# A change to a kernel

A Trainium2 kernel in raw Bass. Each change is traced through the code before it is run; then its result is given, and at the end why.

## The inputs

From the reference program:

~~~python
kernel_name = 'mk_perceiver_d2_seqx_r4_0a54f1'
~~~

The reference program's inputs, by name, type and shape:

~~~text
x: float32 [2, 256, 256]
ctx_1024: float32 [2, 4096, 256]
mask_BxS2_bk1: bool [2, 4096]
L0_xattn_Wq: float32 [256, 256]
L0_xattn_Wk: float32 [256, 256]
L0_xattn_Wv: float32 [256, 256]
L0_xattn_Wo: float32 [256, 256]
L0_attn_W_qkv: float32 [256, 768]
L0_attn_u_qkv: float32 [768]
L0_attn_sigma_qkv: float32 [1]
L0_attn_W_proj: float32 [256, 256]
L0_attn_u_proj: float32 [256]
L0_attn_sigma_proj: float32 [1]
L0_ffn_P_w: float32 [64, 256]
L0_ffn_U1: float32 [12, 64]
L0_ffn_U2: float32 [12, 64]
L0_ffn_U3: float32 [12, 64]
L0_ffn_W1: float32 [12, 256, 256]
L0_ffn_W2: float32 [12, 256, 256]
L0_ffn_b2: float32 [12, 256]
L1_xattn_Wq: float32 [256, 1024]
L1_xattn_bq: float32 [1024]
L1_xattn_Wk: float32 [256, 1024]
L1_xattn_bk: float32 [1024]
L1_xattn_Wv: float32 [256, 1024]
L1_xattn_bv: float32 [1024]
L1_xattn_Wo: float32 [1024, 256]
L1_xattn_bo: float32 [256]
L1_xattn_ln_gamma: float32 [256]
L1_xattn_ln_beta: float32 [256]
L1_attn_Wq: float32 [256, 256]
L1_attn_Wk: float32 [256, 256]
L1_attn_Wv: float32 [256, 256]
L1_attn_Wo: float32 [256, 256]
L1_ffn_w_gate: float32 [768, 256]
L1_ffn_w_up: float32 [768, 256]
L1_ffn_w_down: float32 [256, 768]
~~~

## The kernel

This version passes the check below. Parts that the changes do not touch are left out, as marked.

~~~python
import concourse.bass as bass
from concourse import mybir
from contextlib import ExitStack
F32 = mybir.dt.float32
F16 = mybir.dt.float16
BF16 = mybir.dt.bfloat16
U8 = mybir.dt.uint8
ALU = mybir.AluOpType
ACT = mybir.ActivationFunctionType
AX = mybir.AxisListType
P = 128
B = 2
SQ = 256
NT = B * SQ // P
TOK = B * SQ
D = 256
KT = D // P
SK = 4096
# ... lines 19 to 21 left out
def hold(eng, sem, value, passed):
    eng.wait_ge(sem, value)
    eng.sem_inc(passed, 1)
class Chip:
    def __init__(self, nc, ctx):
        self.nc, self.ctx, self.sems = nc, ctx, []
        self.sem_scope = ctx.enter_context(ExitStack())
        self.s_all = self.psum("s_all", 2048)
        self.s_ps = [self.s_all[:, 0:1024], self.s_all[:, 1024:2048]]
        self.s_banks = [self.s_all[:, i * 512:(i + 1) * 512] for i in range(4)]
        self.a_all, self.o_all = self.psum("a_all", 1024), self.psum("o_all", 1024)
        self.a_ps = [self.a_all[:, 0:512], self.a_all[:, 512:1024]]
        self.o_ps = [self.o_all[:, 0:512], self.o_all[:, 512:1024]]
        self.banks = [self.a_ps[0][:, :], self.a_ps[1][:, :], self.o_ps[0][:, :], self.o_ps[1][:, :],
                      *self.s_banks]
        self.x = self.sb("x", [P, NT, D], F32)
        self.xn = self.sb("xn", [P, NT, D], F32)
        self.xnT = self.sb("xnT", [P, KT, TOK], F32)
        self.ident = self.sb("ident", [P, P], F32)
        self.ones = self.sb("ones", [P, P], F32)
        self.half = self.sb("half", [P, 8], F32)
    def psum(self, name, cols):
        return self.ctx.enter_context(self.nc.psum_tensor(name, [P, cols], F32))
    def sb(self, name, shape, dt, scope=None):
        return (scope or self.ctx).enter_context(self.nc.sbuf_tensor(name, shape, dt))
    def sem(self, name):
        self.sems.append(self.sem_scope.enter_context(self.nc.semaphore(name)))
        return self.sems[-1]
# ... lines 50 to 69 left out
def load_constants(chip, x_dram, query_weight, context):
    nc = chip.nc
    loaded, made = chip.sem("x_loaded"), chip.sem("const_made")
    with nc.Block() as block:
        @block.sync
        def _(sp):
            sp.dma_start(chip.x[:], x_dram.rearrange("(t p) d -> p t d", p=P)).then_inc(loaded, 16)
            query_weight.loads(sp)
            context.first_loads(sp)
            sp.wait_ge(loaded, 16)
        @block.gpsimd
        def _(pool):
            pool.memset(chip.ones[:], 1.0).then_inc(made, 1)
            pool.memset(chip.half[:], -0.5).then_inc(made, 1)
            pool.memset(chip.ident[:], 0.0).then_inc(made, 1)
# ... lines 85 to 91 stand in the diff
        mv = chip.sb(f"{tag}_mv", [P, NT, 2], F32, scope)
        ve = chip.sb(f"{tag}_ve", [P, NT], F32, scope)
        rs = chip.sb(f"{tag}_rs", [P, NT], F32, scope)
        stats, var, rstd, xn_done, tr, tr_out = (
            chip.sem(f"{tag}_{n}") for n in ("stats", "var", "rstd", "xn", "tr", "trout"))
        with nc.Block() as block:
            @block.sync
            def _(sp):
                for p in after:
                    p.loads(sp)
            @block.vector
            def _(dve):
                for t in range(NT):
                    dve.bn_stats(st[:, t, :], chip.x[:, t, :]).then_inc(stats, 1)
                dve.wait_ge(stats, NT)
                for t in range(NT):
                    dve.bn_aggr(mv[:, t, :], st[:, t, :]).then_inc(stats, 1)
                dve.wait_ge(stats, 2 * NT)
                dve.tensor_scalar(ve[:], mv[:, :, 1], 1e-5, None, ALU.add).then_inc(var, 1)
                dve.wait_ge(rstd, 1)
# ... lines 112 to 125 stand in the diff
                        last = pe.transpose(chip.a_ps[k][:, t * P:(t + 1) * P],
                                            chip.xn[:, t, k * P:(k + 1) * P], chip.ident[:])
# ... lines 128 to 133 stand in the diff
    def __init__(self, chip, tag, scope, dram):
        self.src = dram.rearrange("(k p) n -> p k n", p=P)
        self.w = chip.sb(f"{tag}_pw", list(self.src.shape), F32, scope)
        self.loaded = chip.sem(f"{tag}_pld")
    def loads(self, sp):
        sp.dma_start(self.w[:], self.src).then_inc(self.loaded, 16)
    def work(self, pool):
        pass
class Context:
    def __init__(self, chip, scope, ctxT, weights, bias_k):
        self.weights, self.bias_k = weights, bias_k
        self.wf = [chip.sb(f"wf{i}", [P, KT, NH * hd], F32, scope) for i, hd in enumerate((16, 16, 64, 64))]
        self.bk = chip.sb("bk", [P, NH * 64 // P], F32, scope)
        self.cf = [chip.sb(f"cf{j}", [P, KT, CH], F32, scope) for j in range(2)]
        self.ctx_v = ctxT.rearrange("(k p) t -> p k t", p=P)
        self.bk_loaded = chip.sem("bk_loaded")
        self.w_loaded, self.c_loaded = [chip.sem(f"w_loaded{i}") for i in range(4)], [chip.sem(f"c_loaded{j}") for j in range(2)]
# ... lines 151 to 157 left out
def project_context(chip, context, mask, mask_out, scratch, beside):
# ... lines 159 to 173 left out
    with ExitStack() as scope:
# ... lines 175 to 193 left out
        def halves(j, n):
            l, kind, m, s = tiles[n]
            bank = chip.banks[(j * NTILE + n) % NB]
# ... lines 197 to 202 left out
        with nc.Block() as block:
            @block.sync
            def _(sp):
# ... lines 206 to 208 left out
                def step(it, j, last):
                    if not last:
                        hold(sp, c_lo, it * 2 + (j + 1), passed)
                        sp.dma_start(cf[j][:], ctx_v[:, :, bass.ds(it * (2 * CH) + (2 + j) * CH, CH)]).then_inc(c_loaded[j], 16)
                    def split(l, kind):
                        n = max(n for n, tile in enumerate(tiles) if tile[:2] == (l, kind))
                        hold(sp, lo_done, tile_no(it, j, n + 1) + NB, passed)
                    for l in range(2):
                        kd = scratch[l][0].rearrange("h (m p) t -> h p m t", p=P)
                        split(l, "k")
                        for h in range(2):
                            sp.dma_start(kd[h, :, :, bass.ds(it * (2 * CH) + j * CH, CH)], kst[l][h][j][:]).then_inc(stage_free[j], 16)
                        vd = scratch[l][1].rearrange("h p c e -> p h c e")
                        split(l, "v")
                        sp.dma_start(vd[:, :, bass.ds(it * (2 * SUB) + j * SUB, SUB), :], vst[l][j][:]).then_inc(stage_free[j], 16)
                with sp.Fori(0, PAIRS - 1) as it:
                    for j in range(2):
                        step(it, j, False)
# ... lines 227 to 267 left out
            def _(act):
                for i in range(4):
                    act.wait_ge(context.w_loaded[i], 16)
                    act.activation(wh[i][:], wf[i][:], ACT.Copy).then_inc(w_hi, 1)
                    if i == 1:
                        act.wait_ge(c_loaded[0], 16)
                        act.activation(chi[0][:], cf[0][:], ACT.Copy).then_inc(c_hi, 1)
                act.wait_ge(context.bk_loaded, 16)
                def step(it, j, last):
                    act.wait_ge(stage_free[j], it * (OUTS * 16) + 16)
                    for n, (l, kind, m, s) in enumerate(tiles):
                        if n == NTILE // 2 and not last:
                            act.wait_ge(c_loaded[1 - j], it * 16 + 16 * (1 + j))
                            act.activation(chi[1 - j][:], cf[1 - j][:], ACT.Copy).then_inc(c_hi, 1)
                        act.wait_ge(tile_ready, tile_no(it, j, n + 1))
                        src, hi, _lo = halves(j, n)
                        if l == 1 and kind == "k":
                            act.activation(hi, src, ACT.Identity, bias=bk[:, m:m + 1]).then_inc(hi_done, 1)
# ... lines 286 to 293 left out
            def _(dve):
# ... lines 295 to 303 left out
                def step(it, j, last):
                    for n, (l, kind, m, s) in enumerate(tiles):
# ... lines 306 to 309 left out
                        src, hi, lo = halves(j, n)
# ... lines 311 to 320 left out
def project_queries(chip, tag, weight, hd, q_dram):
    nc = chip.nc
    MT = NH * hd // P
    with ExitStack() as scope:
# ... lines 325 to 328 left out
        with nc.Block() as block:
            @block.sync
            def _(sp):
                qd = q_dram.rearrange("h (m p) t -> h p m t", p=P)
# ... lines 333 to 357 left out
class SmallCrossBuffers:
    def __init__(self, chip, tag, scope, q_dram, k_dram, v_dram):
        self.q_dram, self.k_dram, self.v_dram = q_dram, k_dram, v_dram
        self.k = [chip.sb(f"{tag}_k{w}", [P, SK // 2], F16, scope) for w in range(4)]
        self.qa = [chip.sb(f"{tag}_qa{w}", [P, SQ], F16, scope) for w in range(4)]
        self.qb = [chip.sb(f"{tag}_qb{w}", [P, SQ], F16, scope) for w in range(4)]
        self.v = [chip.sb(f"{tag}_v{w}", [P, SK // P, 33], F16, scope) for w in range(4)]
        self.vf = [chip.sb(f"{tag}_vf{w}", [P, SK // P, 32], F32, scope) for w in range(4)]
        self.loaded = [chip.sem(f"{tag}_ld{w}") for w in range(4)]
        self.rows_in = [chip.sem(f"{tag}_rows{w}") for w in range(4)]
    def load_rows(self, eng, w, mask_rows, key_rows, q_rows):
        b, half = w // 2, SK // 2
# ... lines 370 to 374 left out
    def load(self, eng, it, w):
        b, j, half = w // 2, w % 2, SK // 2
# ... lines 377 to 386 left out
def cross_attention_small(chip, tag, buffers, att, mask_rows, key_rows, q_rows, fold, after=()):
# ... lines 388 to 396 left out
    with ExitStack() as scope:
        kbuf, qa, qb, v, vf, loaded, rows_in = (buffers.k, buffers.qa, buffers.qb, buffers.v, buffers.vf,
# ... lines 399 to 403 left out
        ident = chip.sb(f"{tag}_ident", [P, P], F16, scope)
# ... lines 405 to 413 left out
        o_copied, x_ready, x_done, rd_done = (chip.sem(f"{tag}_{n}") for n in ("oc", "xr", "xd", "rdd"))
# ... lines 415 to 471 left out
        with nc.Block() as block:
# ... lines 473 to 487 left out
            def _(pe):
# ... lines 489 to 500 left out
                def chunk(u, place, a, n):
                    w, qt, c, h = a[1], n // 8, n // 2 % 4, n % 2
                    if n == 0:
                        pe.wait_ge(preset[w], PRESETS)
                        pe.wait_ge(rows_in[w], 16 * ROWS)
                        pe.wait_ge(loaded[w], a[0] * (16 * NLOAD) + 16 * NLOAD)
                    r = slice(64 * h, 64 * h + 64)
                    pe.matmul(bank(place)[:], qa[w][r, qt * P:(qt + 1) * P], kbuf[w][r, c * 512:(c + 1) * 512],
                              start=True, stop=True).then_inc(chunk_ready, 1)
# ... lines 510 to 652 left out
class WideCrossBuffers:
    def __init__(self, chip, tag, scope, q_dram, k_dram, v_dram):
        self.q_dram, self.k_dram, self.v_dram = q_dram, k_dram, v_dram
        self.k = [[chip.sb(f"{tag}_k{w}{part}", [P, SK // 2], F16, scope) for part in range(2)] for w in range(4)]
        self.q = [[chip.sb(f"{tag}_q{w}{part}", [P, SQ], F16, scope) for part in range(2)] for w in range(4)]
        self.v = [chip.sb(f"{tag}_v{w}", [P, SK // P, 129], F16, scope) for w in range(4)]
        self.k_loaded = [chip.sem(f"{tag}_kld{w}") for w in range(4)]
        self.q_loaded = [chip.sem(f"{tag}_qld{w}") for w in range(4)]
        self.v_loaded = [chip.sem(f"{tag}_vld{w}") for w in range(4)]
        self.qh = chip.sb(f"{tag}_qh", [P, NH * 64 // P, TOK], F16, scope)
        self.ql = chip.sb(f"{tag}_ql", [P, NH * 64 // P, TOK], F16, scope)
        self.hi, self.lo = chip.sem(f"{tag}_qhd"), chip.sem(f"{tag}_qlod")
        self.first_written, self.written = chip.sem(f"{tag}_qw0"), chip.sem(f"{tag}_qw")
    def loads(self, sp):
        self.load_keys(sp, 0, 0)
    def load_keys(self, eng, it, w):
        b, head, half = w // 2, bass.ds(it * 128 + (w % 2) * 64, 64), SK // 2
        for part in range(2):
# ... lines 671 to 675 left out
        for part in range(2):
# ... lines 677 to 683 left out
def project_queries_wide(chip, tag, weight, bias_q, buffers):
    nc = chip.nc
    MT = NH * 64 // P
    with ExitStack() as scope:
        w, qh, ql = weight.w, buffers.qh, buffers.ql
        bq = chip.sb(f"{tag}_bq", [P, MT], F32, scope)
        loaded, ready, hi, lo = chip.sem(f"{tag}_ld"), chip.sem(f"{tag}_rdy"), buffers.hi, buffers.lo
        with nc.Block() as block:
            @block.sync
            def _(sp):
                sp.dma_start(bq[:], bias_q).then_inc(loaded, 16)
                qd = buffers.q_dram.rearrange("h (m p) t -> h p m t", p=P)
# ... lines 696 to 727 left out
def cross_attention_wide(chip, tag, buffers, att):
# ... lines 729 to 735 left out
    with ExitStack() as scope:
# ... lines 737 to 777 left out
        with nc.Block() as block:
            @block.sync
            def _(sp):
                def turn(a):
                    i = a[1] % 2
                    sp.wait_ge(nm_done, nth(a, 1, 1))
                    for h in range(2):
                        sp.dma_start(qm[i][64 * h:64 * h + 1, :], nm[i][:]).then_inc(qm_turned, 16)
# ... lines 786 to 791 left out
                qd = buffers.q_dram.rearrange("h (m p) t -> h p m t", p=P)
# ... lines 793 to 896 left out
            def _(act):
                def turn(a):
                    i = a[1] % 2
                    act.wait_ge(nm_done, nth(a, 1, 1))
                    for h in range(2):
                        act.dma_start(qm[i][64 * h:64 * h + 1, :], nm[i][:]).then_inc(qm_turned, 16)
                def scaled(a):
# ... lines 904 to 906 left out
                    for t in range(2):
                        act.activation(att[:, 2 * b + t, bass.ds(a[0] * (2 * hd) + (a[1] % 2) * hd, hd)], ov[i][:, t, :], ACT.Copy,
                                       scale=rd[i][:, t:t + 1]).then_inc(att_done, 1)
# ... lines 910 to 978 left out
def rows_project(chip, tag, src, dims, weight, finish, bias_in=None, after=()):
    nc = chip.nc
    K = dims // P
    with ExitStack() as scope:
# ... lines 983 to 985 left out
        bias_ld, tr, tr_out, ready, done = (chip.sem(f"{tag}_{n}") for n in ("bld", "tr", "trout", "rdy", "done"))
# ... lines 987 to 1035 left out
class NormRows:
    def __init__(self, chip, scope, bo, gamma, beta):
        self.chip, self.src = chip, (bo, gamma, beta)
        self.rows = [chip.sb(f"nr_row{i}", [P, D], F32, scope) for i in range(3)]
        self.residual = chip.sb("nr_residual", [P, NT, D], F32, scope)
        self.shifted = chip.sb("nr_shifted", [P, NT, D], F32, scope)
        self.loaded, self.made = chip.sem("nr_ld"), chip.sem("nr_made")
# ... lines 1043 to 1051 left out
def normed_output(chip, tag, acc, rows):
    nc = chip.nc
    with ExitStack() as scope:
        st = chip.sb(f"{tag}_st", [P, NT, 6], F32, scope)
# ... lines 1056 to 1058 left out
        step, var, rstd = (chip.sem(f"{tag}_{n}") for n in ("step", "var", "rstd"))
# ... lines 1060 to 1082 left out
class SpectralScale:
    def __init__(self, chip, tag, scope, w_dram, n, u_dram, sp_dram, out):
        self.chip, self.n, self.out = chip, n, out
        self.w_dram, self.u_dram, self.sp_dram = w_dram, u_dram, sp_dram
        self.w = chip.sb(f"{tag}_w", [P, KT, n], F32, scope)
        self.u = chip.sb(f"{tag}_u", [P, n], F32, scope)
        self.prm = chip.sb(f"{tag}_prm", [P, 1], F32, scope)
        self.wu = chip.sb(f"{tag}_wu", [P, KT, n], F32, scope)
        self.a = chip.sb(f"{tag}_a", [P, KT], F32, scope)
        self.q = chip.sb(f"{tag}_q", [P, 8], F32, scope)
        self.loaded, self.step = chip.sem(f"{tag}_ld"), chip.sem(f"{tag}_step")
# ... lines 1094 to 1097 left out
    def work(self, pool):
        w, u, wu, a, q, n = self.w, self.u, self.wu, self.a, self.q, self.n
        done = 0
        def link(ins):
            nonlocal done
            done += 1
            ins.then_inc(self.step, 1)
            pool.wait_ge(self.step, done)
# ... lines 1106 to 1132 left out
def self_attention(chip, tag, weights, att, beside, scale=None, mask=None, spread=None, scales=None):
# ... lines 1134 to 1139 left out
    with ExitStack() as scope:
# ... lines 1141 to 1144 left out
        ident = chip.sb(f"{tag}_ident", [P, P], F16, scope)
# ... lines 1146 to 1150 left out
        rc = [chip.sb(f"{tag}_rc{i}", [P, 2, 4], F32, scope) for i in range(2)]
# ... lines 1152 to 1166 left out
        with nc.Block() as block:
# ... lines 1168 to 1190 left out
            def _(pe):
# ... lines 1192 to 1235 left out
                def turn():
                    pe.wait_ge(nm_done, NS)
                    pe.wait_ge(lo_done, NQK)
                    for t in range(NT):
                        last = pe.matmul(pbank[2][:, t * P:(t + 1) * P], nm[:, t].rearrange("p j e -> p (j e)"), ident[:],
                                         start=(t == 0), stop=True, skip_group_check=True)
                    last.then_inc(turned, 1)
# ... lines 1243 to 1420 left out
class ExpertWeights:
    def __init__(self, chip, scope, w1T, w2T, pT, uT, b2):
        L, DA = 12, 64
        self.pw = chip.sb("ew_pw", [P, KT, DA], F32, scope)
        self.uw = chip.sb("ew_uw", [DA, 3 * L], F32, scope)
        self.bb = chip.sb("ew_bb", [L, D], F32, scope)
        self.router = ((self.pw[:], pT.rearrange("(k p) n -> p k n", p=P)), (self.uw[:], uT), (self.bb[:], b2))
        self.router_loaded = chip.sem("ew_rld")
        self.src = (w1T, w2T)
        self.ws = [chip.sb(f"ew{i}", [P, KT, 12 * D], F32, scope) for i in range(2)]
        self.hi = [chip.sb(f"ewh{i}", [P, KT, 12 * D], F16, scope) for i in range(2)]
        self.lo = [chip.sb(f"ewl{i}", [P, KT, 12 * D], F16, scope) for i in range(2)]
        self.loaded, self.split = chip.sem("ew_ld"), chip.sem("ew_split")
# ... lines 1434 to 1438 left out
    def pieces(self, i):
        step = 12 * D if i == 0 else 3 * D
# ... lines 1441 to 1443 left out
    def halve(self, pool, i):
        done = self.parts(0) if i else 0
# ... lines 1446 to 1454 left out
def experts(chip, tag, weights):
# ... lines 1456 to 1459 left out
    with ExitStack() as scope:
        pw, uw, bb, ld = weights.pw, weights.uw, weights.bb, weights.router_loaded
# ... lines 1462 to 1481 left out
        with nc.Block() as block:
# ... lines 1483 to 1545 left out
            def _(act):
                for k in range(KT):
                    act.activation(xh[0][:, k, :], chip.xnT[:, k, :], ACT.Copy).then_inc(xh_done, 1)
                act.wait_ge(address_ready, 1)
                act.activation(xa[:], chip.banks[0][0:DA, :], ACT.Copy).then_inc(address_copied, 1)
# ... lines 1551 to 1553 left out
                act.activation(c3T[:], chip.banks[0][0:L, :], ACT.Copy).then_inc(c3_copied, 1)
# ... lines 1555 to 1557 left out
                def hidden_high(t):
                    act.wait_ge(h_turned, t + 1)
                    act.activation(xh[1][:, :, t * P:(t + 1) * P], chip.banks[t][:, 0:D].rearrange("p (k t) -> p k t", k=KT),
                                   ACT.Copy).then_inc(hh_done, 1)
# ... lines 1562 to 1570 left out
            def _(dve):
                dve.memset(gt[:].rearrange("p c i j -> p c (i j)")[:, :, 0:L * L:L + 1], 0.0)
                for k in range(KT):
                    dve.wait_ge(xh_done, k + 1)
                    dve.tensor_tensor(xl[0][:, k, :], chip.xnT[:, k, :], xh[0][:, k, :], ALU.subtract).then_inc(xl_done, 1)
                dve.wait_ge(z_ready, 1)
                dve.tensor_copy(z[:].rearrange("p (r t) l -> p r t l", r=R),
                                chip.banks[1][:, 0:NC3 * L].rearrange("p (t r l) -> p r t l", r=R, l=L)).then_inc(z_done, 1)
                dve.wait_ge(z_done, 1)
                dve.tensor_reduce(mz[:], z[:], AX.X, ALU.max).then_inc(z_done, 1)
                dve.wait_ge(z_done, 2)
                dve.tensor_tensor(ez[:], z[:], mz[:].unsqueeze(2).to_broadcast([P, NC3, L]), ALU.subtract).then_inc(z_done, 1)
# ... lines 1583 to 1591 left out
                def rank(layer):
                    cs = columns(layer)
                    dve.wait_ge(compared, L * (layer + 1))
                    dve.tensor_reduce(rk[:, cs], gt[:, cs], AX.X, ALU.add).then_inc(weighed, 1)
                def weigh(layer):
                    cs, done = columns(layer), 5 * layer
                    n = cs.stop - cs.start
                    dve.wait_ge(weighed, done + 1)
                    dve.wait_ge(exp_done, 1)
                    dve.scalar_tensor_tensor(out=ez[:, cs], in0=rk[:, cs], scalar=2.5, in1=ez[:, cs], op0=ALU.is_lt,
                                             op1=ALU.mult).then_inc(weighed, 1)
                    dve.wait_ge(weighed, done + 2)
                    dve.tensor_reduce(mz[:, cs], ez[:, cs], AX.X, ALU.add).then_inc(weighed, 1)
                    dve.wait_ge(weighed, done + 3)
                    dve.reciprocal(mz[:, cs], mz[:, cs]).then_inc(weighed, 1)
                    dve.wait_ge(weighed, done + 4)
                    dve.tensor_tensor(cz[:, cs], ez[:, cs], mz[:, cs].unsqueeze(2).to_broadcast([P, n, L]), ALU.mult).then_inc(weighed, 1)
                def tile(i, n):
# ... lines 1610 to 1613 left out
                    for h in range(2):
                        src = chip.banks[4 + n % 4][:, h * D:(h + 1) * D]
                        c = cz[:, i * NT + t, 2 * e + h:2 * e + h + 1]
                        if i == 0 and e == 0 and h == 0:
                            dve.tensor_scalar(to, src, c, None, ALU.mult).then_inc(acc, 1)
                        else:
# ... lines 1620 to 1623 left out
                            dve.scalar_tensor_tensor(out=to, in0=src, scalar=c, in1=to, op0=ALU.mult, op1=ALU.add).then_inc(acc, 1)
                def hidden_low(t):
                    dve.wait_ge(hh_done, t + 1)
                    ts = slice(t * P, (t + 1) * P)
                    dve.tensor_tensor(xl[1][:, :, ts], chip.banks[t][:, 0:D].rearrange("p (k t) -> p k t", k=KT),
                                      xh[1][:, :, ts], ALU.subtract).then_inc(hl_done, 1)
# ... lines 1630 to 1634 left out
                for n in range(NTL):
# ... lines 1636 to 1643 left out
                    if n == 17:
                        dve.wait_ge(bias_ready, 1)
                        dve.tensor_tensor(chip.x[:], chip.o_all[:].rearrange("p (t d) -> p t d", t=NT), chip.x[:], ALU.add).then_inc(biased, 1)
# ... lines 1647 to 1651 left out
                    if n < 2:
                        hidden_low(2 + n)
                dve.wait_ge(acc, 4 * NTL)
MAGIC = 12582912.0
class DequantisedWeights:
    def __init__(self, chip, tag, scope, mats, outs):
        self.mats = mats
        F = 1536
        self.NBK = F // 32
# ... lines 1661 to 1667 stand in the diff
            o = rows // P
            wv = self.flat(i)
            for k in range(cols // P):
                for o0 in range(0, o, 4):
                    on = min(4, o - o0)
                    self.jobs.append((i, outs[i][:, k, o0 * P:(o0 + on) * P],
                                      [wv[:, o0 + a, k * P:(k + 1) * P] for a in range(on)]))
    def flat(self, i):
        return self.w[i][:].rearrange("p b e -> p (b e)").rearrange("p (o c) -> p o c", o=self.mats[i].shape[0] // P)
# ... lines 1677 to 1682 stand in the diff
        dve.tensor_reduce(s[:], w[:], AX.X, ALU.max, apply_absolute_value=True).then_inc(self.scaled, 1)
        dve.wait_ge(self.scaled, 3 * i + 1)
        dve.tensor_scalar(s[:], s[:], 1.0 / 7.0, 1e-12, ALU.mult, ALU.max).then_inc(self.scaled, 1)
        dve.wait_ge(self.scaled, 3 * i + 2)
        dve.reciprocal(r[:], s[:]).then_inc(self.scaled, 1)
    def work(self, pool):
        done = 0
        def link(ins):
            nonlocal done
            done += 1
            ins.then_inc(self.step, 1)
            pool.wait_ge(self.step, done)
        NBK = self.NBK
        for i in range(3):
            w, s, r = self.w[i], self.s[i], self.r[i]
            wide = lambda a: a[:].unsqueeze(2).to_broadcast([P, NBK, 32])
            pool.wait_ge(self.scaled, 3 * (i + 1))
            link(pool.tensor_tensor(w[:], w[:], wide(r), ALU.mult))
# ... lines 1701 to 1724 stand in the diff
                n = 0
# ... lines 1726 to 1822 stand in the diff
                for t in range(NT):
                    sp.wait_ge(out, t + 1)
                    sp.dma_start(ov[:, t, :], chip.x[:, t, :]).then_inc(stored, 16)
                sp.wait_ge(stored, 16 * NT)
def perceiver(nc, t, out):
    with ExitStack() as ctx:
        chip = Chip(nc, ctx)
        scratch = [(nc.dram_tensor(f"keys{l}", [2, NH * hd, B * SK], F16).ap(),
                    nc.dram_tensor(f"values{l}", [NH, P, B * SK // P, 1 + 2 * hd], F16).ap())
                   for l, hd in enumerate((16, 64))]
        queries = [nc.dram_tensor(f"queries{l}", [2, NH * hd, TOK], F16).ap() for l, hd in enumerate((16, 64))]
        mask_out = nc.dram_tensor("mask_rows", [B, SK], F16).ap()
        sc = chip.sb("sn", [P, 2], F32)
        with ExitStack() as scope:
            spectral = [SpectralScale(chip, "sq", scope, t["s0w"], 3 * D, t["s0u"], t["s0s"], sc[:, 0:1]),
                        SpectralScale(chip, "sp", scope, t["s0p"], D, t["s0pu"], t["s0ps"], sc[:, 1:2])]
            context = Context(chip, scope, t["ctxT"], [(t["a0k"], t["a0v"]), (t["a1k"], t["a1v"])], t["a1bk"])
            with ExitStack() as inner:
                wq = Prefetch(chip, "q0", inner, t["a0q"])
                load_constants(chip, t["x"], wq, context)
                layer_norm(chip, "ln0")
                project_queries(chip, "q0", wq, 16, queries[0])
            project_context(chip, context, t["mask"], mask_out, scratch, spectral)
        with ExitStack() as block0:
            wo = Prefetch(chip, "o0", block0, t["a0o"])
            weights = [Prefetch(chip, f"s0{n}", block0, t[f"s0{n}"]) for n in "qkv"]
            with ExitStack() as scope:
                att = chip.sb("att0", [P, NT, D], F32, scope)
                with ExitStack() as inner:
                    buffers = SmallCrossBuffers(chip, "x0", inner, queries[0], *scratch[0])
                    cross_attention_small(chip, "x0", buffers, att, mask_out, t["ones2"], t["qrows"], t["fold"], after=[wo, *weights])
                rows_project(chip, "o0", att, D, wo, add_to_x(chip))
            layer_norm(chip, "ln1")
            with ExitStack() as scope:
# ... lines 1857 to 1859 left out
                self_attention(chip, "s0", weights, att, [expert_weights, wo], scale=sc[:, 0:1], mask=t["causal"])
                def finish(dve, n, done):
                    dve.scalar_tensor_tensor(out=chip.x[:, n, :], in0=chip.banks[n][:, 0:D], scalar=sc[:, 1:2],
                                             in1=chip.x[:, n, :], op0=ALU.mult, op1=ALU.add).then_inc(done, 1)
                rows_project(chip, "o1", att, D, wo, finish)
                layer_norm(chip, "ln2")
                experts(chip, "moe", expert_weights)
        chip.recycle_semaphores()
        with ExitStack() as scope:
            acc = chip.sb("acc1", [P, NT, D], F32, scope)
            att = chip.sb("att2", [P, NT, NH * 64], F32, scope)
            with ExitStack() as inner:
                buffers = WideCrossBuffers(chip, "x1", inner, queries[1], *scratch[1])
                with ExitStack() as innermost:
                    wq = Prefetch(chip, "q1", innermost, t["a1q"])
                    layer_norm(chip, "ln3", after=[wq, buffers])
# ... lines 1876 to 1879 left out
            def finish(dve, n, done):
                if n == 0:
                    dve.wait_ge(rows.made, 2)
                dve.tensor_tensor(acc[:, n, :], chip.banks[n][:, 0:D], rows.residual[:, n, :], ALU.add).then_inc(done, 1)
            rows_project(chip, "o2", att, NH * 64, wo, finish, bias_in=t["a1bv"], after=[rows])
            normed_output(chip, "no", acc, rows)
        with ExitStack() as scope:
            weights = [Prefetch(chip, f"s1{n}", scope, t[f"s1{n}"]) for n in "qkv"]
            wo = Prefetch(chip, "o3", scope, t["s1o"])
            upT = chip.sb("upT", [P, KT, 768], F32, scope)
            gateT = chip.sb("gateT", [P, KT, 768], F32, scope)
            downT = chip.sb("downT", [P, 6, D], F32, scope)
            dequantised = DequantisedWeights(chip, "dq", scope, [t["f1u"], t["f1g"], t["f1d"]], [upT, gateT, downT])
            layer_norm(chip, "ln4", after=[*weights, wo])
            with ExitStack() as inner:
# ... lines 1895 to 1902 stand in the diff
    from concourse.bass_utils import run_bass_kernel_spmd
    def a(name):
        return np.asarray(inputs[name])
    def columns(name):
        return a(name).reshape(-1, P).T
    def pad_heads(w):
        out = np.zeros((w.shape[0], NH, 32), w.dtype)
        out[:, :, :16] = w.reshape(w.shape[0], NH, 16)
        return out.reshape(w.shape[0], NH * 32)
    spread = np.zeros((P, P), np.float32)
    for h in range(4):
        spread[32 * h:32 * h + 16, 32 * h + 16] = 1 / 15
# ... lines 1915 to 1919 left out
    host = {
        "x": a("x").reshape(TOK, D), "ctxT": a("ctx_1024").reshape(B * SK, D).T,
# ... lines 1922 to 1935 left out
        "s1o": a("L1_attn_Wo"), "spread": spread,
# ... lines 1937 to 1944 left out
    out = nc.dram_tensor("out_0", (TOK, D), F32, kind="ExternalOutput").ap()
# ... lines 1946 to 1948 left out
~~~

## The check

Each version is built for the chip and then run in the instruction-level simulator with its race detector on. The run must end, and the outputs must be finite and agree with the reference within bounds. A version can fail by a data race, a semaphore race, a deadlock, NaN or inf, wrong values, a read of memory that it has not written, or a refusal by the build. The simulator fills memory that was never written with NaN and refuses most reads of bytes that still belong to an earlier tile.

## Change 1, to the kernel above

~~~diff
--- before.py
+++ after.py
@@ -85,7 +85,7 @@
             pool.wait_ge(made, 3)
             pool.affine_select(out=chip.ident[:], in_=chip.ident[:], compare_op=ALU.not_equal, fill=1.0,
                                base=0, pattern=[[-1, P]], channel_multiplier=1).then_inc(made, 1)
-def layer_norm(chip, tag, after=()):
+def layer_norm(chip, tag, after=(), turned=None, scales=None):
     nc = chip.nc
     with ExitStack() as scope:
         st = chip.sb(f"{tag}_st", [P, NT, 6], F32, scope)
@@ -112,14 +112,22 @@
                 for t in range(NT):
                     dve.tensor_scalar(chip.xn[:, t, :], chip.x[:, t, :], mv[:, t, 0:1], rs[:, t:t + 1],
                                       ALU.subtract, ALU.mult).then_inc(xn_done, 1)
+                if scales is not None:
+                    dve.wait_ge(xn_done, NT)
+                    dve.tensor_reduce(scales.am[:, 0:1], chip.xn[:], AX.XY, ALU.max, apply_absolute_value=True).then_inc(scales.found, 1)
                 dve.wait_ge(tr, 1)
                 dve.tensor_copy(chip.xnT[:, 0, :], chip.a_ps[0][:]).then_inc(var, 1)
             @block.gpsimd
             def _(pool):
                 pool.wait_ge(var, 1)
                 pool.tensor_tensor(rs[:], ve[:], chip.half[:, 0:NT], ALU.pow).then_inc(rstd, 1)
+                if scales is not None:
+                    pool.partition_all_reduce(scales.idle[:], chip.half[:, 0:1], P, bass.bass_isa.ReduceOp.absmax)
+                    scales.over_rows(pool, 0)
             @block.tensor
             def _(pe):
+                if turned is not None:
+                    turned.turn(pe)
                 pe.wait_ge(xn_done, NT)
                 for k in range(KT):
                     for t in range(NT):
@@ -128,6 +136,8 @@
                     last.then_inc(tr, 1)
             @block.scalar
             def _(act):
+                if turned is not None:
+                    turned.keep(act)
                 act.wait_ge(tr, 2)
                 act.activation(chip.xnT[:, 1, :], chip.a_ps[1][:], ACT.Copy).then_inc(tr_out, 1)
 class Prefetch:
@@ -1661,7 +1671,8 @@
         self.w = [chip.sb(f"{tag}_w{i}", [P, self.NBK, 32], F32, scope) for i in range(3)]
         self.s = [chip.sb(f"{tag}_s{i}", [P, self.NBK], F32, scope) for i in range(3)]
         self.r = [chip.sb(f"{tag}_r{i}", [P, self.NBK], F32, scope) for i in range(3)]
-        self.loaded, self.step, self.scaled = (chip.sem(f"{tag}_{n}") for n in ("ld", "step", "scaled"))
+        self.chip = chip
+        self.loaded, self.step, self.scaled, self.tr, self.kept = (chip.sem(f"{tag}_{n}") for n in ("ld", "step", "scaled", "tr", "kept"))
         self.jobs = []
         for i in range(3):
             rows, cols = mats[i].shape
@@ -1677,6 +1688,17 @@
     def loads(self, sp):
         for i in range(3):
             sp.dma_start(self.flat(i), self.mats[i].rearrange("(o p) c -> p o c", p=P)).then_inc(self.loaded, 16)
+    def turn(self, pe):
+        for n, (_i, _dst, srcs) in enumerate(self.jobs):
+            if n >= 4:
+                pe.wait_ge(self.kept, n - 3)
+            for a, src in enumerate(srcs):
+                last = pe.transpose(self.chip.banks[4 + n % 4][:, a * P:(a + 1) * P], src, self.chip.ident[:])
+            last.then_inc(self.tr, 1)
+    def keep(self, act):
+        for n, (_i, dst, srcs) in enumerate(self.jobs):
+            act.wait_ge(self.tr, n + 1)
+            act.activation(dst, self.chip.banks[4 + n % 4][:, 0:len(srcs) * P], ACT.Copy).then_inc(self.kept, 1)
     def scales(self, dve, i):
         w, s, r = self.w[i], self.s[i], self.r[i]
         dve.wait_ge(self.loaded, 48)
@@ -1701,24 +1723,36 @@
             link(pool.tensor_scalar(w[:], w[:], MAGIC, MAGIC, ALU.add, ALU.subtract))
             link(pool.tensor_scalar(w[:], w[:], 7.0, -8.0, ALU.min, ALU.max))
             link(pool.tensor_tensor(w[:], w[:], wide(s), ALU.mult))
-def quantised_ffn(chip, tag, dequantised, upT, gateT, downT, out_dram):
+class FeedForwardScales:
+    def __init__(self, chip, tag, scope):
+        self.am, self.ar, self.sc, self.rc = (chip.sb(f"{tag}_{n}", [P, 5], F32, scope) for n in ("am", "ar", "sc", "rc"))
+        self.idle = chip.sb(f"{tag}_idle", [P, 1], F32, scope)
+        self.found, self.spread = chip.sem(f"{tag}_amd"), chip.sem(f"{tag}_ard")
+    def over_rows(self, pool, i):
+        pool.wait_ge(self.found, i + 1)
+        pool.partition_all_reduce(self.ar[:, i:i + 1], self.am[:, i:i + 1], P, bass.bass_isa.ReduceOp.absmax).then_inc(self.spread, 1)
+def quantised_ffn(chip, tag, scales, upT, gateT, downT, out_dram):
     nc = chip.nc
     I6 = 6
     QM = 32767.0
+    gate_bank = [chip.banks[m] for m in range(I6)]
+    up_bank = [chip.banks[(I6 + m) % 8] for m in range(I6)]
     with ExitStack() as scope:
         xq = chip.sb(f"{tag}_xq", [P, KT, TOK], F32, scope)
         up = chip.sb(f"{tag}_up", [P, I6, TOK], F32, scope)
         gate = chip.sb(f"{tag}_gate", [P, I6, TOK], F32, scope)
         sg = chip.sb(f"{tag}_sg", [P, I6, TOK], F32, scope)
-        am = chip.sb(f"{tag}_am", [P, 5], F32, scope)
-        cm = chip.sb(f"{tag}_cm", [P, 2 * I6], F32, scope)
-        magic = chip.sb(f"{tag}_magic", [P, 1], F32, scope)
-        cmd, magic_set = chip.sem(f"{tag}_cmd"), chip.sem(f"{tag}_magic")
-        ar = chip.sb(f"{tag}_ar", [P, 5], F32, scope)
-        sc = chip.sb(f"{tag}_sc", [P, 5], F32, scope)
-        rc = chip.sb(f"{tag}_rc", [P, 5], F32, scope)
-        st, amd, ard, mm, ev, sgd, dn, out, qd = (chip.sem(f"{tag}_{x}") for x in ("st", "amd", "ard", "mm", "ev", "sgd", "dn", "out", "qd"))
-        stored, tr, tro = chip.sem(f"{tag}_stored"), chip.sem(f"{tag}_tr"), chip.sem(f"{tag}_tro")
+        silu = chip.sb(f"{tag}_silu", [P, I6, TOK], F32, scope)
+        cm = chip.sb(f"{tag}_cm", [P, 4 * I6], F32, scope)
+        magic = chip.sb(f"{tag}_magic", [P, 2], F32, scope)
+        warm = chip.sb(f"{tag}_warm", [P, 1], F32, scope)
+        am, ar, sc, rc, found, spread = scales.am, scales.ar, scales.sc, scales.rc, scales.found, scales.spread
+        linked, magic_set, scale_done = chip.sem(f"{tag}_st"), chip.sem(f"{tag}_magic"), chip.sem(f"{tag}_scd")
+        x_done, gate_ready, up_ready, chunk_max = (chip.sem(f"{tag}_{x}") for x in ("xqd", "gm", "um", "cmd"))
+        gate_round, gate_done, sg_done, sg_round, sg_whole = (chip.sem(f"{tag}_{x}") for x in ("gr", "gq", "sgd", "sgr", "sgw"))
+        up_round, up_done, silu_done, silu_round = (chip.sem(f"{tag}_{x}") for x in ("ur", "uq", "sid", "sir"))
+        down_round, down_done, y_ready, out, stored = (chip.sem(f"{tag}_{x}") for x in ("dr", "dq", "dn", "out", "stored"))
+        product_done = chip.sem(f"{tag}_prd")
         with nc.Block() as block:
             @block.vector
             def _(dve):
@@ -1726,97 +1760,163 @@
                 def link(ins):
                     nonlocal n
                     n += 1
-                    ins.then_inc(st, 1)
-                    dve.wait_ge(st, n)
+                    ins.then_inc(linked, 1)
+                    dve.wait_ge(linked, n)
                 def scale(i, factor=1.0 / QM):
-                    dve.wait_ge(ard, i + 1)
+                    dve.wait_ge(spread, i + 1)
                     link(dve.tensor_scalar(sc[:, i:i + 1], ar[:, i:i + 1], factor, 1e-12, ALU.mult, ALU.max))
                     link(dve.reciprocal(rc[:, i:i + 1], sc[:, i:i + 1]))
-                def rounded(t, src, factor):
-                    link(dve.tensor_scalar(t, src, factor, MAGIC, ALU.mult, ALU.add))
-                    link(dve.tensor_scalar(t, t, MAGIC + QM, MAGIC - QM - 1.0, ALU.min, ALU.max))
-                def qdq(i, t, src):
-                    scale(i)
-                    rounded(t, src, rc[:, i:i + 1])
-                    dve.tensor_scalar(t, t, MAGIC, sc[:, i:i + 1], ALU.subtract, ALU.mult).then_inc(qd, 1)
-                def chunk_maxima(first):
-                    for n in range(first, first + I6):
-                        dve.wait_ge(ev, n + 1)
-                        dve.tensor_reduce(cm[:, n:n + 1], (gate if n < I6 else up)[:, n % I6, :], AX.X, ALU.max, apply_absolute_value=True).then_inc(cmd, 1)
-                    dve.wait_ge(cmd, first + I6)
-                    i = 1 + first // I6
-                    dve.tensor_reduce(am[:, i:i + 1], cm[:, first:first + I6], AX.X, ALU.max).then_inc(amd, 1)
-                dve.memset(magic[:], MAGIC).then_inc(magic_set, 1)
-                dve.tensor_reduce(am[:, 0:1], chip.xnT[:], AX.XY, ALU.max, apply_absolute_value=True).then_inc(amd, 1)
-                qdq(0, xq[:], chip.xnT[:])
-                chunk_maxima(0)
-                qdq(1, gate[:], gate[:])
-                chunk_maxima(I6)
-                qdq(2, up[:], up[:])
-                dve.wait_ge(qd, 3)
-                dve.wait_ge(sgd, 2)
-                link(dve.tensor_scalar(sg[:], sg[:], MAGIC + 65535.0, MAGIC, ALU.min, ALU.max))
-                link(dve.scalar_tensor_tensor(out=gate[:], in0=sg[:], scalar=MAGIC, in1=gate[:], op0=ALU.subtract, op1=ALU.mult))
-                dve.tensor_reduce(am[:, 3:4], gate[:], AX.XY, ALU.max, apply_absolute_value=True).then_inc(amd, 1)
+                def chunk(part, m, src):
+                    c = part * I6 + m
+                    dve.tensor_reduce(cm[:, c:c + 1], src, AX.X, ALU.max, apply_absolute_value=True).then_inc(chunk_max, 1)
+                def largest(i, part, total):
+                    dve.wait_ge(chunk_max, total)
+                    dve.tensor_reduce(am[:, i:i + 1], cm[:, part * I6:(part + 1) * I6], AX.X, ALU.max).then_inc(found, 1)
+                def up_max(m):
+                    dve.wait_ge(up_ready, m + 1)
+                    chunk(1, m, up_bank[m])
+                def gate_back(m):
+                    dve.wait_ge(gate_round, m + 1)
+                    dve.tensor_scalar(gate[:, m, :], gate[:, m, :], MAGIC, sc[:, 1:2], ALU.subtract, ALU.mult).then_inc(gate_done, 1)
+                def silu_max(m):
+                    dve.wait_ge(sg_whole, m + 1)
+                    dve.wait_ge(gate_done, m + 1)
+                    dve.scalar_tensor_tensor(out=silu[:, m, :], in0=sg[:, m, :], scalar=65535.0, in1=gate[:, m, :],
+                                             op0=ALU.min, op1=ALU.mult).then_inc(silu_done, 1)
+                def whole(m):
+                    dve.wait_ge(sg_round, m + 1)
+                    dve.tensor_scalar(sg[:, m, :], sg[:, m, :], MAGIC, None, ALU.subtract).then_inc(sg_whole, 1)
+                def silu_chunk(m):
+                    dve.wait_ge(silu_done, m + 1)
+                    chunk(2, m, silu[:, m, :])
+                def up_back(m):
+                    dve.wait_ge(up_round, m + 1)
+                    dve.tensor_scalar(up[:, m, :], up[:, m, :], MAGIC, sc[:, 2:3], ALU.subtract, ALU.mult).then_inc(up_done, 1)
+                def product(m):
+                    dve.wait_ge(silu_round, m + 1)
+                    dve.wait_ge(up_done, m + 1)
+                    dve.scalar_tensor_tensor(out=gate[:, m, :], in0=silu[:, m, :], scalar=MAGIC, in1=up[:, m, :],
+                                             op0=ALU.subtract, op1=ALU.mult).then_inc(product_done, 1)
+                def product_chunk(m):
+                    dve.wait_ge(product_done, m + 1)
+                    chunk(3, m, gate[:, m, :])
+                dve.memset(magic[:, 0:1], MAGIC).then_inc(magic_set, 1)
+                dve.memset(magic[:, 1:2], -MAGIC).then_inc(magic_set, 1)
+                scale(0)
+                for k in range(KT):
+                    link(dve.tensor_scalar(xq[:, k, :], chip.xnT[:, k, :], rc[:, 0:1], MAGIC, ALU.mult, ALU.add))
+                    dve.tensor_scalar(xq[:, k, :], xq[:, k, :], MAGIC, sc[:, 0:1], ALU.subtract, ALU.mult).then_inc(x_done, 1)
+                for m in range(I6):
+                    dve.wait_ge(gate_ready, m + 1)
+                    chunk(0, m, gate_bank[m])
+                largest(1, 0, I6)
+                scale(1)
+                dve.sem_inc(scale_done, 1)
+                for m in range(I6):
+                    gate_back(m)
+                    if m in (1, 3, 5):
+                        up_max(m // 2)
+                silu_max(0)
+                up_max(3)
+                silu_chunk(0)
+                for m in range(1, 4):
+                    silu_max(m)
+                    if m < 3:
+                        up_max(3 + m)
+                    silu_chunk(m)
+                    if m == 2:
+                        largest(2, 1, 2 * I6 + 3)
+                scale(2)
+                dve.sem_inc(scale_done, 1)
+                for m in range(4, I6):
+                    whole(m)
+                    silu_max(m)
+                    silu_chunk(m)
+                largest(3, 2, 3 * I6)
+                for m in range(4):
+                    up_back(m)
                 scale(3, 2.0 ** -16 / QM)
                 link(dve.tensor_scalar(rc[:, 3:4], rc[:, 3:4], 2.0 ** -16, None, ALU.mult))
-                rounded(gate[:], gate[:], rc[:, 3:4])
-                link(dve.scalar_tensor_tensor(out=gate[:], in0=gate[:], scalar=MAGIC, in1=up[:], op0=ALU.subtract, op1=ALU.mult))
-                dve.tensor_reduce(am[:, 4:5], gate[:], AX.XY, ALU.max, apply_absolute_value=True).then_inc(amd, 1)
-                dve.wait_ge(ard, 5)
+                dve.sem_inc(scale_done, 1)
+                for m in range(4, I6):
+                    up_back(m)
+                product(0)
+                for m in range(1, I6):
+                    product(m)
+                    product_chunk(m - 1)
+                product_chunk(I6 - 1)
+                largest(4, 3, 4 * I6)
+                dve.wait_ge(spread, 5)
                 link(dve.tensor_scalar(ar[:, 4:5], ar[:, 4:5], sc[:, 3:4], None, ALU.mult))
                 scale(4)
                 link(dve.tensor_tensor(rc[:, 4:5], rc[:, 4:5], sc[:, 3:4], ALU.mult))
-                rounded(gate[:], gate[:], rc[:, 4:5])
-                dve.tensor_scalar(gate[:], gate[:], MAGIC, sc[:, 4:5], ALU.subtract, ALU.mult).then_inc(qd, 1)
+                dve.sem_inc(scale_done, 1)
+                link(dve.tensor_scalar(gate[:, 0, :], gate[:, 0, :], rc[:, 4:5], MAGIC, ALU.mult, ALU.add))
+                for m in range(I6):
+                    if m:
+                        dve.wait_ge(down_round, m)
+                    dve.tensor_scalar(gate[:, m, :], gate[:, m, :], MAGIC, sc[:, 4:5], ALU.subtract, ALU.mult).then_inc(down_done, 1)
                 for t in range(NT):
-                    dve.wait_ge(dn, t + 1)
+                    dve.wait_ge(y_ready, t + 1)
                     dve.tensor_tensor(chip.x[:, t, :], chip.banks[t][:, 0:D], chip.x[:, t, :], ALU.add).then_inc(out, 1)
             @block.gpsimd
             def _(pool):
-                for i in range(5):
-                    pool.wait_ge(amd, i + 1)
-                    pool.partition_all_reduce(ar[:, i:i + 1], am[:, i:i + 1], P, bass.bass_isa.ReduceOp.absmax).then_inc(ard, 1)
-            jobs = dequantised.jobs
+                for i in range(1, 5):
+                    scales.over_rows(pool, i)
             @block.tensor
             def _(pe):
-                for n, (_i, _dst, srcs) in enumerate(jobs):
-                    if n >= 4:
-                        pe.wait_ge(tro, n - 3)
-                    for a, src in enumerate(srcs):
-                        last = pe.transpose(chip.banks[4 + n % 4][:, a * P:(a + 1) * P], src, chip.ident[:])
-                    last.then_inc(tr, 1)
-                pe.wait_ge(tro, len(jobs))
-                pe.wait_ge(qd, 1)
-                for n in range(2 * I6):
-                    w = gateT if n < I6 else upT
-                    m = n % I6
-                    if n >= 4:
-                        pe.wait_ge(ev, n - 3)
+                for m in range(I6):
                     for k in range(KT):
-                        last = pe.matmul(chip.banks[n % 4], w[:, k, m * P:(m + 1) * P], xq[:, k, :],
-                                         start=(k == 0), stop=(k == KT - 1))
-                    last.then_inc(mm, 1)
-                pe.wait_ge(ev, 2 * I6)
-                pe.wait_ge(qd, 4)
-                for t in range(NT):
-                    for k in range(I6):
+                        if m == 0:
+                            pe.wait_ge(x_done, k + 1)
+                        last = pe.matmul(gate_bank[m], gateT[:, k, m * P:(m + 1) * P], xq[:, k, :], start=(k == 0), stop=(k == KT - 1))
+                    last.then_inc(gate_ready, 1)
+                for m in range(I6):
+                    if m >= 2:
+                        pe.wait_ge(gate_round, m - 1)
+                    for k in range(KT):
+                        last = pe.matmul(up_bank[m], upT[:, k, m * P:(m + 1) * P], xq[:, k, :], start=(k == 0), stop=(k == KT - 1))
+                    last.then_inc(up_ready, 1)
+                pe.wait_ge(up_round, I6)
+                for k in range(I6):
+                    pe.wait_ge(down_done, k + 1)
+                    for t in range(NT):
                         last = pe.matmul(chip.banks[t][:, 0:D], gate[:, k, t * P:(t + 1) * P], downT[:, k, :],
                                          start=(k == 0), stop=(k == I6 - 1))
-                    last.then_inc(dn, 1)
+                        if k == I6 - 1:
+                            last.then_inc(y_ready, 1)
             @block.scalar
             def _(act):
-                for n, (_i, dst, srcs) in enumerate(jobs):
-                    act.wait_ge(tr, n + 1)
-                    act.activation(dst, chip.banks[4 + n % 4][:, 0:len(srcs) * P], ACT.Copy).then_inc(tro, 1)
-                for n in range(2 * I6):
-                    act.wait_ge(mm, n + 1)
-                    act.activation((gate if n < I6 else up)[:, n % I6, :], chip.banks[n % 4], ACT.Copy).then_inc(ev, 1)
-                act.wait_ge(qd, 2)
-                act.activation(sg[:], gate[:], ACT.Sigmoid).then_inc(sgd, 1)
-                act.wait_ge(sgd, 1)
-                act.wait_ge(magic_set, 1)
-                act.activation(sg[:], sg[:], ACT.Identity, bias=magic[:], scale=65536.0).then_inc(sgd, 1)
+                def rounded(out, src, i, done):
+                    act.activation(out, src, ACT.Identity, bias=magic[:, 0:1], scale=rc[:, i:i + 1]).then_inc(done, 1)
+                def sigmoid(m):
+                    act.wait_ge(gate_done, m + 1)
+                    act.activation(sg[:, m, :], gate[:, m, :], ACT.Sigmoid).then_inc(sg_done, 1)
+                def sigmoid_round(m):
+                    act.wait_ge(sg_done, m + 1)
+                    act.activation(sg[:, m, :], sg[:, m, :], ACT.Identity, bias=magic[:, 0:1], scale=65536.0).then_inc(sg_round, 1)
+                def sigmoid_whole(m):
+                    act.wait_ge(sg_round, m + 1)
+                    act.activation(sg[:, m, :], sg[:, m, :], ACT.Identity, bias=magic[:, 1:2]).then_inc(sg_whole, 1)
+                act.wait_ge(magic_set, 2)
+                act.activation(warm[:], magic[:, 0:1], ACT.Sigmoid)
+                act.wait_ge(scale_done, 1)
+                for m in range(I6):
+                    rounded(gate[:, m, :], gate_bank[m], 1, gate_round)
+                for m in range(I6):
+                    sigmoid(m)
+                    sigmoid_round(m)
+                    if m < 4:
+                        sigmoid_whole(m)
+                act.wait_ge(scale_done, 2)
+                for m in range(I6):
+                    rounded(up[:, m, :], up_bank[m], 2, up_round)
+                act.wait_ge(scale_done, 3)
+                for m in range(I6):
+                    rounded(silu[:, m, :], silu[:, m, :], 3, silu_round)
+                act.wait_ge(scale_done, 4)
+                for m in range(1, I6):
+                    rounded(gate[:, m, :], gate[:, m, :], 4, down_round)
             @block.sync
             def _(sp):
                 ov = out_dram.rearrange("(t p) d -> p t d", p=P)
@@ -1895,8 +1995,9 @@
                 att = chip.sb("att3", [P, NT, D], F32, inner)
                 self_attention(chip, "s1", weights, att, [dequantised], spread=t["spread"], scales=dequantised.scales)
                 rows_project(chip, "o3", att, D, wo, add_to_x(chip))
-            layer_norm(chip, "ln5")
-            quantised_ffn(chip, "f1", dequantised, upT, gateT, downT, out)
+            scales = FeedForwardScales(chip, "f1", scope)
+            layer_norm(chip, "ln5", turned=dequantised, scales=scales)
+            quantised_ffn(chip, "f1", scales, upT, gateT, downT, out)
 def kernel(**inputs):
     import numpy as np
     import concourse.bacc as bacc
~~~

### Trace

1. The diff, hunk by hunk.
   - `layer_norm` gains `turned` and `scales`. DVE reduces `chip.xn` into `scales.am[:, 0:1]`. Pool runs two `partition_all_reduce`. PE runs `turned.turn` into banks 4..7, and ACT runs `turned.keep`.
   - `DequantisedWeights` gains `self.chip`, the semaphores `tr` and `kept`, and the methods `turn` and `keep`.
   - The new `FeedForwardScales` holds `am/ar/sc/rc` [P,5], `idle`, `found` and `spread`.
   - `quantised_ffn` is rewritten with `gate_bank` = 0..5, `up_bank` = 6,7,0,1,2,3, new `silu`, `warm`, a 24-column `cm`, a 2-column `magic` and about 20 semaphores. The callers are changed to match.

2. The moved transposes. `mats` give 768x256 twice and 256x768 once, so the jobs are 4+4+6 = 14. Job 0 uses bank 4, job 4 bank 4 again after `pe.wait_ge(self.kept, 1)`, and job 13 bank 5 after `kept` 10, which is job 9, the previous user of bank 5. ACT reads after `self.tr >= n+1`, and the increment sits on the last transpose of the job. The Trainium skill states that MATMULs complete in program order, so that increment covers all transposes of the job. Layer norm itself uses `a_ps`, banks 0 and 1, so there is no overlap. The sources `self.w` are finished in the `self_attention` block, two blocks earlier.

3. Can the ln5 block lock? PE's `turn` needs only `kept`, ACT's `keep` needs only `self.tr`, and both come first on their queues. DVE reaches `xn_done`, reduces, increments `found`, then waits on `tr`, which PE posts after `turn`. Pool waits `var`, posts `rstd`, then waits `found >= 1`. No cycle exists.

4. The removed wait `pe.wait_ge(tro, len(jobs))` guarded `upT`/`gateT`/`downT`. ACT now writes them in ln5's Block, and PE reads them in the next one. Does the block end order them? The passing ffn read `chip.xnT[:, 1, :]` on DVE, written by ACT under `tr_out`, and the printed lines wait on `tr_out` nowhere, so a Block's end must drain the engines. The same edge frees banks 0..7 for the gate matmuls.

5. New names. `scales.am[:, 0]` comes from `xn` instead of `xnT`: the same values, since `xnT` is its transpose, so the maximum is equal. `idle` is written from `chip.half`, set by Pool at the start, and never read. The second reduce touches only `ar` and `am`. SBUF growth is 12 KiB for `silu`, in a scope with upT/gateT/downT 18 KiB, weights 18 KiB and ffn tiles 52 KiB, far below the limit. Semaphores grow by about 12, after a recycle; an exact total depends on left-out lines.

6. The gate phase. `scale(0)` waits `spread >= 1`, then each k is rounded with a `link` wait and finished into `x_done`. PE at m=0 waits `x_done` 1, then 2. `gate_ready` m+1 lets DVE read bank m while PE writes bank m+1 or later. `largest(1, 0, 6)` waits for six `chunk_max`, increments `found` to 2, and Pool answers with `spread` 2. `scale(1)` ends with linked instructions, so `dve.sem_inc(scale_done, 1)` cannot precede their completion.

7. Could an up matmul overwrite a gate bank still in use? m=0,1 write banks 6,7, idle by then. m=2 writes bank 0 after `gate_round >= 1`, ACT's read of bank 0; DVE's read of it precedes `scale_done`. m=5 writes bank 3 after `gate_round >= 4`. ACT meanwhile reads bank 4 or 5. The distance is exact, so no bank conflict arises here.

8. The `chunk_max` counts: 6 after gate; `up_max` 0,1,2 give 9; `up_max(3)` 10, `silu_chunk(0)` 11; m=1 gives 12 and 13; m=2 gives 14 and 15. `largest(2, 1, 2 * I6 + 3)` waits for 15, covering every up chunk. m=3 gives 16; m=4,5 reach 18, as `largest(3, 2, 18)` asks. The product chunks reach 24, as the last asks. `found` is therefore 2, 3, 4, 5 in the order Pool takes them.

9. `sg_whole` has two writers: ACT for m<4 and DVE's `whole` for m=4,5. Could DVE's increment satisfy a wait meant for ACT? DVE passes `sg_whole >= 4` in `silu_max(3)` before `whole(4)` issues, and ACT has exactly four increments. So 5 can only be `whole(4)`; `whole(5)` issues after the wait for 5. No ambiguity remains.

10. Lock across engines: ACT finishes all sigmoids from `gate_done` alone, then waits `scale_done` 2. DVE before that needs `sg_whole` 4, `up_ready` 6 and `spread` 3. PE needs `gate_round` up to 4, posted earlier. Next, ACT posts `up_round`, DVE's `up_back(0..3)` uses it, then `scale(3)` and `scale_done` 3. `up_back(4..5)` needs only `up_round`. `product` needs `silu_round` and `up_done`. Every wait has an earlier producer.

11. In-place buffers. ACT rewrites `silu` after `scale_done` 3, by when 18 chunks have been read. DVE's `product(m)` overwrites `gate[:, m, :]` after `silu_round`; ACT's sigmoid of that m was already ordered by `sg_whole` or `sg_round`. ACT rewrites `gate` 1..5 after `scale_done` 4, behind `chunk_max` 24. DVE rounds slice 0 itself under `link`. For m=1 it waits `down_round` 1, which is ACT's first, m=1; for m=5 it waits 5.

12. The down matmuls wait `up_round` 6, so banks 0..3 (up m=2..5) have been read by ACT, and by DVE before `scale_done` 2. With k outside and t inside, four accumulation groups are open at once, but in four different banks, so each `start` clears only its own. DVE adds bank t after `y_ready` t+1 while PE writes later banks.

13. Arithmetic. The clamps at ±QM are gone. Does anything exceed them? The largest value times `rc` is 32767 within a few ulps, and it rounds to 32767. The sigmoid: `65536*s + MAGIC`, then minus MAGIC by ACT (`magic[:, 1:2]`) or DVE, then `min` 65535, equals the old clip since s is not negative. `rc[:, 3]` carries 2^-16 for the unscaled product, and `rc[:, 4]` carries `sc[:, 3]`. ACT's multiply-add rounds once instead of twice, a difference of rare single steps.

14. Operands: `activation` with [P,1] bias and scale pointers is stated as allowed by the Trainium skill for ScalarE; sources may lie in PSUM. Pool touches SBUF only. `magic_set` 2 precedes `warm` and every use of `magic`.

15. Weighing: no fault was found. The riskiest access is the up matmul into bank 0 after its gate readers, closed by `pe.wait_ge(gate_round, m - 1)` together with `scale_done`. Remaining doubt lies in the semaphore total and the shared `sg_whole`. The forecast is that the version passes.

Verdict before the run: it passes the check (chance of passing: 87 in 100).

### Result

The version passed the check. It also gave the right result on a Trainium2 chip.

## Why change 1 passed

A near version failed with a semaphore race:

~~~text
SemaphoreRace: DVE (I-19897) waits for semaphore $135 f1_dr >= 1, which can be met by Activation (I-20047) (incremented it to 1) and also by DVE (I-19895) (incremented it to 6): on hardware the wait may pass after either.
~~~

From that version to this one:

~~~diff
--- before.py
+++ after.py
@@ -1852,7 +1852,8 @@
                 link(dve.tensor_tensor(rc[:, 4:5], rc[:, 4:5], sc[:, 3:4], ALU.mult))
                 dve.sem_inc(scale_done, 1)
-                dve.tensor_scalar(gate[:, 0, :], gate[:, 0, :], rc[:, 4:5], MAGIC, ALU.mult, ALU.add).then_inc(down_round, 1)
+                link(dve.tensor_scalar(gate[:, 0, :], gate[:, 0, :], rc[:, 4:5], MAGIC, ALU.mult, ALU.add))
                 for m in range(I6):
-                    dve.wait_ge(down_round, m + 1)
+                    if m:
+                        dve.wait_ge(down_round, m)
                     dve.tensor_scalar(gate[:, m, :], gate[:, m, :], MAGIC, sc[:, 4:5], ALU.subtract, ALU.mult).then_inc(down_done, 1)
                 for t in range(NT):
~~~

The easiest place to break is the rounding of `gate` before the down matmuls. Slice 0 is rounded by DVE, slices 1 to 5 by ACT, and DVE then rewrites each in place.

In the near version DVE's rounding of slice 0 also did `.then_inc(down_round, 1)`, so `f1_dr` had two unordered sources: five ACT increments and one by DVE. The message shows the wait for >= 1 met by ACT (to 1) or by DVE (to 6). I-19895 is likely slice 0's rounding and I-19897 its write-back. With ACT's increment the wait could pass before DVE's rounding had landed. The Trainium skill says the Vector engine's drain does not make a same-engine read-after-write safe.

This version rounds slice 0 under `link`, which increments `linked` and waits `dve.wait_ge(linked, n)`. `down_round` is then raised only by ACT's `rounded(gate[:, m, :], gate[:, m, :], 4, down_round)`, m = 1 to 5. `if m: dve.wait_ge(down_round, m)` therefore counts exactly slice m.

The rule, that a wait must not be meetable by different unordered increments, comes from the message. `sg_whole` also has two writers, but DVE's `whole(4)` issues only after `silu_max(3)` has waited for 4, ACT's full count.

The trace in hindsight. The forecast was right. Step 11 reaches the deciding place: slice 0 "under `link`", then `down_round` 1 for m=1 and 5 for m=5. It does not ask whether DVE also raises that semaphore; step 9 asks exactly that, but of `sg_whole`.

Step 13 is false at "The clamps at ±QM": the old bounds were MAGIC + QM and MAGIC - QM - 1, so -32768 below. The conclusion stands.

These counts recompute: 14 jobs, `chunk_max` 15, 18 and 24, twelve more semaphores.

Step 2's finished `self.w` rests partly on left-out lines of `self_attention`, and step 4's Block drain is an inference. The pass settles, for the checker, the semaphore total and `sg_whole`; the chip run adds one right result.

To carry over. When work on slices of one buffer is divided between two engines, check that each semaphore a wait counts is raised by one engine only, or that each increment the wait does not count is ordered after that wait or after the increments it counts.
